# A change to a kernel

A Trainium2 kernel in raw Bass. Each change is traced through the code before it is run; then its result is given, and at the end why.

## The inputs

The reference program's inputs, by name, type and shape:

~~~text
x: float32 [16, 128, 128]
ctx_1024: float32 [16, 128, 128]
fside_BxS2_0: float32 [16, 128]
itok_BxS2_0_7: int32 [16, 128]
mask_BxS2_bf0: bool [16, 128]
L0_attn_w_qkv: float32 [128, 384]
L0_attn_w_out: float32 [128, 128]
L0_xattn_Wq: float32 [128, 128]
L0_xattn_Wk_b: float32 [8, 128, 128]
L0_xattn_Wv_b: float32 [8, 128, 128]
L0_xattn_Wo: float32 [128, 128]
L0_xattn_bo: float32 [128]
L0_ffn_in_proj_w: float32 [384, 128]
L0_ffn_in_proj_b: float32 [384]
L0_ffn_out_proj_w: float32 [128, 128]
L0_ffn_out_proj_b: float32 [128]
L0_ffn_ln1_g: float32 [128]
L0_ffn_ln1_b: float32 [128]
L0_ffn_ln2_g: float32 [128]
L0_ffn_ln2_b: float32 [128]
L0_ffn_wg: float32 [128, 8]
L0_ffn_w1: float32 [8, 128, 512]
L0_ffn_b1: float32 [8, 512]
L0_ffn_w2: float32 [8, 512, 128]
L0_ffn_b2: float32 [8, 128]
~~~

## The kernel

This version passes the check below. Parts that the changes do not touch are left out, as marked.

~~~python
import numpy as np
import concourse.bass as bass
from concourse import mybir
from contextlib import ExitStack
B, S, D = 16, 128, 128
H, HD = 16, 8
NBUCKET = 8
MH, MHD = 4, 32
E, FF = 8, 512
CAP = B * S // E
EPS = 1e-5
MASKED = float(2 ** 100)
QUADS = 4
T = 2 * B
PERIODS = range(-4, T + 6)
Y0_STATS, Y0_ROWS, Y0_TURN = 20, 21, 22
def live(t):
    return 0 <= t < T
SORT_TILES = 23
SORT_GROUP = 4
SORT_GROUPS = 6
SORT_FROM = 6
def sort_group(p):
    return p - SORT_FROM if 0 <= p - SORT_FROM < SORT_GROUPS else None
def tiles_of(i):
    return range(SORT_GROUP * i, min(SORT_GROUP * (i + 1), SORT_TILES))
def decoder_kernel(nc, x, ctx, fside, fsideT, itokT, pad, padT, w_qkv, w_out, wq, wkv, wo, bo,
# ... lines 28 to 31 left out
    ALU, ACT, AX = mybir.AluOpType, mybir.ActivationFunctionType, mybir.AxisListType
    FC = FF // 128
    nloads = [0]
    NPOS = S // B
    st = ExitStack()
    with st:
        def sb(name, shape, dt=f32):
            return st.enter_context(nc.sbuf_tensor(name, shape, dt))
        def sem(name):
            return st.enter_context(nc.semaphore(name))
        w_qkv_sb = sb("w_qkv_sb", [128, 3 * D])
        w_out_sb = sb("w_out_sb", [128, 2, D])
# ... lines 44 to 56 left out
        ident = sb("ident", [128, 128])
# ... lines 58 to 60 left out
        before = sb("before", [128, 128], bf16)
# ... lines 62 to 89 left out
        xn = sb("xn", [128, D])
        xnT = sb("xnT", [128, S])
# ... lines 92 to 103 left out
        ofT = sb("ofT", [128, S])
# ... lines 105 to 122 left out
        earlier = room[:, 6132:6196].rearrange("p (e f) -> p e f", e=NBUCKET)
# ... lines 124 to 145 left out
        def over_wkv(n, *dims):
            used[0] += n
            part = spare[:, used[0] - n:used[0]]
            return part.rearrange("p (a b) -> p a b", b=dims[0]) if dims else part
# ... lines 150 to 159 left out
        pick_bf = sb("pick_bf", [128, B, E], bf16)
        def kblk(rows, g, n):
            half = (kv_sb[rows, :, :].rearrange("p b n -> p (b n)"),
                    w1t_sb[rows, :, :, :].rearrange("p a b c -> p (a b c)"))[g // 8]\
                .rearrange("p (g j s) -> p g j s", g=B // 2, j=MH)
            return half[:, g % 8:g % 8 + n]
        ps = st.enter_context(nc.psum_tensor("ps", [128, 8, 512], f32))
        bank = [ps[:, i, :] for i in range(8)]
# ... lines 168 to 190 left out
        def bcast(v):
            return v.unsqueeze(2).broadcast_to([128, B, E])
        def group(g):
            return slice(32 * g, 32 * g + 32)
        def v_slots(t):
            pairs = vaug[:, t % 4, :, :].rearrange("p h c -> p (h c)").rearrange("p (m c) -> p m c", c=64)
            return bass.AP(pairs.tensor, pairs.offset, [list(pairs.ap[0]), [64, H // 2], [48, 2], [1, HD]])
        def keysT(t):
            return qk_sb[:, t % 4, 1, :]
        @block.sync
        def _(sp):
# ... lines 202 to 204 left out
            sp.dma_start(x_sb[:, 4:B, :], x[4:B].rearrange("b s d -> s b d")).then_inc(s["x_rest_in"], 16)
            sp.dma_start(w_out_sb[:, 0, :], w_out).then_inc(s["attn_w_in"], 16)
            sp.dma_start(ctx_sb[:, :, :], ctx.rearrange("b s d -> s b d")).then_inc(s["ctx_in"], 16)
            sp.wait_ge(s["zeros_ready"], 1)
# ... lines 209 to 214 left out
            sp.dma_start(wq_sb[:, :], wq).then_inc(s["xw_in"], 16)
            sp.dma_start(w_out_sb[:, 1, :], wo).then_inc(s["xw_in"], 16)
            sp.dma_start(bo_rows[:, :], bo.partition_broadcast(128)).then_inc(s["xw_in"], 16)
            loads = [(w1t_sb[:, :, :, :], w1t.rearrange("e (c p) d -> p e c d", p=128)),
# ... lines 219 to 230 left out
            def bucket_weights(i):
                for t in tiles_of(i):
                    e = sp.value_load(tile_bucket[0:1, t:t + 1], min_val=0, max_val=NBUCKET - 1)
                    sp.dma_start(wkv_sb[:, t % 8, :], wkv[bass.ds(e, 1), :, :].rearrange("o d n -> d (o n)"))\
                      .then_inc(wkv_in[i % 2], 16)
            def masks_to_rows(i):
                sp.wait_ge(s["xmask_ready"], 4 * i + 4)
                sp.wait_ge(s["xmaskT_ready"], 4 * i + 4)
                for a in range(2):
                    sp.dma_start(mask_rows[a, :, 4 * i:4 * i + 4, :], both_masks[:, a, 4 * i:4 * i + 4, :])\
                      .then_inc(s["masks_out"], 16)
            def masks_by_group(i):
                sp.wait_ge(s["masks_out"], 32 * i + 32)
                if i == 3:
                    for g in range(QUADS):
                        sp.wait_ge(sT_done[g], B + 4)
                for a in range(2):
                    rows = mask_rows[a, :, 4 * i:4 * i + 4, :].rearrange("(c r) b k -> r c (b k)", r=32)
                    for g in range(QUADS):
                        sp.dma_start(masks[i][group(g), a].rearrange("r c b k -> r c (b k)"), rows)\
                          .then_inc(masks_in[i], 16)
# ... lines 252 to 255 left out
            rows = ctx_sorted.rearrange("(t p) d -> p t d", p=128)
            sp.dma_start(srt[:, 0:SORT_GROUP, :], rows[:, 0:SORT_GROUP]).then_inc(s["sorted_in"], 16)
            sp.dma_start(srt[:, SORT_GROUP:SORT_TILES, :], rows[:, SORT_GROUP:]).then_inc(s["sorted_rest_in"], 16)
            for i in range(SORT_GROUPS):
                n = len(tiles_of(i))
                sp.wait_ge(s["kvs_copied"], 2 * i + 2)
                rows = kv_sorted[512 * i:512 * i + 128 * n].rearrange("(t p) n -> p t n", p=128)
                sp.dma_start(rows, kv_stage[:, i % 2, 0:n, :]).then_inc(kvs_stored[i % 2], 16)
                if i + 2 < SORT_GROUPS:
                    bucket_weights(i + 2)
# ... lines 266 to 283 left out
        def _(dve):
# ... lines 285 to 294 left out
            def negative_pick():
                dve.wait_ge(s["consts_in"], 48)
                dve.tensor_copy(negsel[:, :, :], heads[:, 1, :].unsqueeze(2).broadcast_to([128, QUADS, S]))\
                   .then_inc(s["ones_ready"], 1)
            def scale_wq():
                dve.wait_ge(s["wqkv_in"], 16)
                dve.tensor_scalar(w_qkv_sb[:, 0:D], w_qkv_sb[:, 0:D], HD ** -0.5, None, ALU.mult)\
                   .then_inc(s["wq_ready"], 1)
            def norm_stats(t):
                if t == 0:
                    dve.wait_ge(s["x_in"], 16)
                if t == 1:
                    dve.wait_ge(s["x_more_in"], 16)
                if t == 4:
                    dve.wait_ge(s["x_rest_in"], 16)
                if t >= B:
                    dve.wait_ge(s["resid_done"], t - B + 1)
                dve.bn_stats(stats[:, :], x_sb[:, t % B, :]).then_inc(s["bn_step"], 1)
            def norm_aggregate(t):
                dve.wait_ge(s["bn_step"], 2 * t + 1)
                if t >= 1:
                    dve.wait_ge(s["xn_ready"], t)
                dve.bn_aggr(mv[:, :], stats[:, :]).then_inc(s["bn_step"], 1)
            def norm_variance(t):
                dve.wait_ge(s["bn_step"], 2 * t + 2)
                if t >= 1:
                    dve.wait_ge(s["pow_done"], t)
                dve.tensor_scalar(veps[:, :], mv[:, 1:2], EPS, None, ALU.add).then_inc(s["veps_ready"], 1)
            def norm_rows(t):
                dve.wait_ge(s["pow_done"], t + 1)
                if t >= 1:
                    dve.wait_ge(s["xT_done"], t)
                dve.tensor_scalar(xn[:, :], x_sb[:, t % B, :], mv[:, 0:1], rstd[:, :],
                                  ALU.subtract, ALU.mult).then_inc(s["xn_ready"], 1)
            def spread(dst, rows):
                return dve.tensor_tensor(dst, rows.unsqueeze(1).broadcast_to([128, QUADS, S]),
                                         heads[:, 0, :].unsqueeze(2).broadcast_to([128, QUADS, S]), ALU.mult)
            def keys_by_head(t):
                if t == 0:
                    dve.wait_ge(s["consts_in"], 48)
                dve.wait_ge(s["qk_copied"], t + 1)
                if t >= 2:
                    dve.wait_ge(s["s_low"], 2 * t - 2)
                    dve.wait_ge(s["s_high"], 2 * t - 2)
                spread(kTm[:, t % 2, :, :], keysT(t)).then_inc(s["kTm_ready"], 1)
            def queries_by_head(t):
                dve.wait_ge(s["qk_copied"], t + 1)
                if t >= 2:
                    for g in range(QUADS):
                        dve.wait_ge(sT_done[g], t - 1)
                spread(qTm[:, t % 2, :, :], qk_sb[:, t % 4, 0, :]).then_inc(s["qTm_ready"], 1)
            def maxima(t):
                m4 = m_pad[:, :].rearrange("p (g c) -> p g c", c=32)
                if t >= 1:
                    dve.wait_ge(s["mT_done"], t)
                dve.wait_ge(s["s_low"], 2 * t + 2)
                dve.tensor_reduce(m4[:, 0:2, 0:QUADS], ps[:, 0:2, :].rearrange("p g (j k) -> p g j k", j=QUADS),
                                  AX.X, ALU.max).then_inc(s["max_low"], 1)
                dve.wait_ge(s["s_high"], 2 * t + 2)
                dve.tensor_reduce(m4[:, 2:4, 0:QUADS], ps[:, 2:4, :].rearrange("p g (j k) -> p g j k", j=QUADS),
                                  AX.X, ALU.max).then_inc(s["max_high"], 1)
            def divide(t):
                dve.wait_ge(s["oTT_done"], t + 1)
                o16 = bank[3][:, 0:2 * S].rearrange("p (h c) -> p h c", c=16)
                dve.reciprocal(rden[:, :], o16[:, :, HD]).then_inc(s["den_done"], 1)
                dve.wait_ge(s["den_done"], t + 1)
                if t >= 2:
                    dve.wait_ge(s["fT_done"], t - 1)
                dve.tensor_tensor(o_sb[:, t % 2, :].rearrange("p (h d) -> p h d", d=HD), o16[:, :, 0:HD],
                                  rden[:, :].unsqueeze(2).broadcast_to([128, H, HD]),
                                  ALU.mult).then_inc(s["o_ready"], 1)
            def residual(t):
                if t >= B:
                    dve.wait_ge(s["bo_added"], t - B + 1)
                dve.wait_ge(s["proj_done"], t + 1)
                rows = x_sb[:, t % B, :]
                dve.tensor_tensor(rows, rows, bank[2][:, 128:256], ALU.add).then_inc(s["resid_done"], 1)
            def bucket_hots():
                dve.wait_ge(s["sort_in"], 48)
                dve.tensor_copy(itok_f, itokT_i[:, :]).then_inc(s["sort_step"], 1)
                dve.wait_ge(s["sort_step"], 1)
                dve.tensor_tensor(hotT, itok_f.unsqueeze(2).broadcast_to([128, B, NBUCKET]),
                                  bucket_no.unsqueeze(1).broadcast_to([128, B, NBUCKET]), ALU.is_equal)\
                   .then_inc(s["counting"], 1)
                dve.wait_ge(s["counting"], 1)
                dve.tensor_reduce(over[:, :, 0], hotT.rearrange("p b e -> p e b"), AX.X, ALU.add)\
                   .then_inc(s["sort_step"], 1)
                dve.wait_ge(s["sort_step"], 2)
                dve.tensor_copy(bucket_sums, over[:, :, 0]).then_inc(s["counting"], 1)
            def bucket_slots():
                done = [2]
                def settle(ins):
                    done[0] += 1
                    ins.then_inc(s["sort_step"], 1)
                    dve.wait_ge(s["sort_step"], done[0])
                dve.wait_ge(s["counts_copied"], 1)
                settle(dve.tensor_tensor(over, counted[:, 128:136].unsqueeze(2).broadcast_to([128, NBUCKET, 16]),
                                         steps_of_128.unsqueeze(1).broadcast_to([128, NBUCKET, 16]), ALU.is_gt))
                settle(dve.tensor_reduce(ntiles, over, AX.X, ALU.add))
                settle(dve.tensor_tensor(earlier, ntiles.unsqueeze(1).broadcast_to([128, NBUCKET, NBUCKET]),
                                         before_e, ALU.mult))
                settle(dve.tensor_reduce(first, earlier, AX.X, ALU.add))
                settle(dve.tensor_tensor(beyond, first, ntiles, ALU.add))
                settle(dve.tensor_scalar(first, first, 128.0, None, ALU.mult))
                settle(dve.tensor_tensor(spot, counted[:, 0:128].rearrange("p (b e) -> p b e", e=NBUCKET),
                                         first.unsqueeze(1).broadcast_to([128, B, NBUCKET]), ALU.add))
                settle(dve.tensor_tensor(spot, spot, hotT, ALU.mult))
                settle(dve.tensor_reduce(slot_f, spot, AX.X, ALU.add))
                dve.tensor_copy(slot_i[:, :], slot_f).then_inc(s["slots_ready"], 1)
                settle(dve.tensor_tensor(passed, beyond.unsqueeze(1).broadcast_to([128, 24, NBUCKET]),
                                         tile_no.unsqueeze(2).broadcast_to([128, 24, NBUCKET]), ALU.is_le))
                settle(dve.tensor_reduce(bucket_f, passed, AX.X, ALU.add))
                dve.tensor_scalar(tile_bucket[:, :], bucket_f, float(NBUCKET - 1), None, ALU.min)\
                   .then_inc(s["buckets_ready"], 1)
            def pad_masks():
                dve.wait_ge(s["times_in"], 64)
                dve.tensor_scalar(negpad, pad_words[:, :, :].bitcast(mybir.dt.uint8), MASKED, -MASKED,
                                  ALU.mult, ALU.add).then_inc(s["negpad_ready"], 1)
                dve.tensor_scalar(negpadT[:, :], padT_words[:, :].bitcast(mybir.dt.uint8), MASKED, -MASKED,
                                  ALU.mult, ALU.add).then_inc(s["negpad_ready"], 1)
                dve.wait_ge(s["negpad_ready"], 2)
            def cross_masks(b):
                dve.scalar_tensor_tensor(xmask[:, b, :], tk[:, b, :], tq[:, b:b + 1], negpad[:, b, :],
                                         ALU.is_le, ALU.mult).then_inc(s["xmask_ready"], 1)
                dve.tensor_scalar(xmaskT[:, b, :], tk[:, b, :], tq[:, b:b + 1], negpadT[:, b:b + 1],
                                  ALU.is_ge, ALU.mult).then_inc(s["xmaskT_ready"], 1)
            def y0_stats(b):
                dve.wait_ge(s["resid_done"], B + b + 1)
                dve.bn_stats(st16[:, b, :], x_sb[:, b, :]).then_inc(s["st_step"], 1)
            def y0_variance(b):
                dve.wait_ge(s["st_step"], b + 1)
                dve.bn_aggr(mv16[:, b, :], st16[:, b, :]).then_inc(s["mv_step"], 1)
                dve.wait_ge(s["mv_step"], b + 1)
                dve.tensor_scalar(ve16[:, b:b + 1], mv16[:, b:b + 1, 1], EPS, None, ALU.add)\
                    .then_inc(s["ve_ready"], 1)
            def y0_rows(b):
                dve.wait_ge(s["rs_ready"], b + 1)
                dve.tensor_scalar(y0[:, b, :], x_sb[:, b, :], mv16[:, b, 0:1], rs16[:, b:b + 1],
                                  ALU.subtract, ALU.mult).then_inc(s["y0_ready"], 1)
            for p in PERIODS:
                if p == -1:
# ... lines 436 to 439 left out
                    norm_rows(3)
                if live(p + 1):
                    maxima(p + 1)
                if live(p + 2) and p != -1:
                    keys_by_head(p + 2)
                if live(p + 4) and p != -1:
# ... lines 446 to 485 left out
            for i in range(4):
# ... lines 487 to 489 left out
                for j in range(MH - 1):
                    rows = slice(MHD * j, MHD * (j + 1))
                    dve.tensor_scalar(kblk(rows, 4 * i, 4)[:, :, j, :], quad[2 * (i % 2) + 1][rows],
                                      inb_col[rows, 1:2], None, ALU.add).then_inc(s["k_ready"], 1)
            def mha_sum(n):
                dve.wait_ge(s["f_exped"], n + 1)
                dve.tensor_reduce(dsum[:, n, :], p_sb[:, (n // 4) % 2, n % 4, :, :], AX.X, ALU.add)\
                    .then_inc(s["f_sum"], 1)
                dve.wait_ge(s["f_sum"], n + 1)
                dve.reciprocal(drec[:, n, :], dsum[:, n, :]).then_inc(s["f_drec"], 1)
# ... lines 500 to 506 left out
            def z_stats(b, k):
                dve.wait_ge(s["z_ready"], B * k + b + 1)
                dve.bn_stats(st16[:, b, :], z16[:, b, :]).then_inc(s["st_step"], 1)
            def pair_variance(b, k):
                dve.wait_ge(s["st_step"], B * (k + 1) + b + 1)
                for a in (b - 1, b):
                    dve.bn_aggr(mv16[:, a, :], st16[:, a, :]).then_inc(s["mv_step"], 1)
                dve.wait_ge(s["mv_step"], B * (k + 1) + b + 1)
                dve.tensor_scalar(ve16[:, b - 1:b + 1], mv16[:, b - 1:b + 1, 1], EPS, None, ALU.add)\
                    .then_inc(s["ve_ready"], 1)
            def z_scaled(b, k, scale):
                dve.wait_ge(s["mv_step"], B * (k + 1) + b + 1)
                dve.scalar_tensor_tensor(z16[:, b, :], z16[:, b, :], mv16[:, b, 0:1], scale, ALU.subtract, ALU.mult)\
                   .then_inc(s["w_ready"], 1)
            def z_rows(b, k, bias, dst, done):
                dve.wait_ge(s["rs_ready"], B + k * (B // 2) + b // 2 + 1)
                dve.wait_ge(s["w_ready"], B * k + b + 1)
                dve.scalar_tensor_tensor(dst[:, b, :], z16[:, b, :], rs16[:, b:b + 1], bias, ALU.mult, ALU.add)\
                   .then_inc(s[done], 1)
# ... lines 526 to 541 left out
            def route(ins):
                routed[0] += 1
                ins.then_inc(s["route_step"], 1)
                dve.wait_ge(s["route_step"], routed[0])
# ... lines 546 to 562 left out
            for m in range(B + 5):
# ... lines 564 to 572 left out
                if 0 <= b < B:
                    dve.wait_ge(s["ffn_done"], b + 1)
                    dve.scalar_tensor_tensor(z16[:, b, :], bank[4 + b % 4][:, 0:D], gate[:, b:b + 1], y1[:, b, :],
                                             ALU.mult, ALU.add).then_inc(s["z_ready"], 1)
                if m >= 5:
                    z_rows(m - 5, 1, x_sb[:, m - 5, :], y0, "out_rows")
# ... lines 579 to 585 left out
        def _(pool):
            pool.wait_ge(s["ones_ready"], 2)
            def norm_power(t):
                pool.wait_ge(s["veps_ready"], t + 1)
                if t >= 1:
                    pool.wait_ge(s["xn_ready"], t)
                pool.tensor_tensor(rstd[:, :], veps[:, :], minus_half[:, :], ALU.pow)\
                    .then_inc(s["pow_done"], 1)
            def scatter_ctx(b):
                if b == 0:
                    pool.wait_ge(s["ctx_in"], 16)
                    pool.wait_ge(s["zero_rows"], 16)
                    pool.wait_ge(s["slots_ready"], 1)
                pool.indirect_dma_start(ctx_sorted[:, :], bass.IndirectOffsetOnAxis(slot_i[:, b:b + 1], 0),
                                        ctx_sb[:, b, :], None).then_inc(s["scattered"], 16)
            def gather_kv(b):
                if b == 0:
                    for done in kvs_stored:
                        pool.wait_ge(done, 8 * SORT_GROUPS)
                pool.indirect_dma_start(kv_sb[:, b, :], None, kv_sorted[:, :],
                                        bass.IndirectOffsetOnAxis(slot_i[:, b:b + 1], 0)).then_inc(kv_in[b // 2], 16)
            def v_place(t):
                pool.wait_ge(kv_in[(t - B) // 2], 32)
                pool.wait_ge(s["pv_done"], t - 2)
                pool.tensor_copy(v_slots(t), kv_sb[:, t - B, D:2 * D].rearrange("p (m w d) -> p m w d", w=2, d=HD))\
                    .then_inc(s["v_placed"], 1)
            def add_bo(t):
                if t == B:
                    pool.wait_ge(s["xw_in"], 48)
                pool.wait_ge(s["xn_ready"], t + 1)
                rows = x_sb[:, t % B, :]
                pool.tensor_tensor(rows, rows, bo_rows[:, :], ALU.add).then_inc(s["bo_added"], 1)
            def y0_power(b):
                pool.wait_ge(s["ve_ready"], b + 1)
                pool.tensor_tensor(rs16[:, b:b + 1], ve16[:, b:b + 1], half16[:, b:b + 1], ALU.pow)\
                    .then_inc(s["rs_ready"], 1)
            for p in PERIODS:
                if live(p + 4):
                    norm_power(p + 4)
                if 0 <= p - Y0_STATS < B:
                    y0_power(p - Y0_STATS)
                if 0 <= p < 5:
                    for b in range(3 * p + min(p, 1), 3 * p + 4):
                        scatter_ctx(b)
                if SORT_FROM + SORT_GROUPS <= p < SORT_FROM + SORT_GROUPS + 8:
# ... lines 631 to 644 left out
            pool.tensor_tensor(x_sb[:, :, :], x_sb[:, :, :], ln_rows[:, 3, :].unsqueeze(1).broadcast_to([128, B, D]),
                               ALU.add).then_inc(s["xb_ready"], 1)
            pool.wait_ge(s["f_xT_done"], B)
            pool.tensor_tensor(y0, y0, ob_rows[:, :].unsqueeze(1).broadcast_to([128, B, D]), ALU.add)\
                .then_inc(s["y0_biased"], 1)
            for n in range(B):
# ... lines 651 to 653 left out
                                   ALU.mult)\
                    .then_inc(s["f_divided"], 1)
            def powers(k):
                for i in range(B // 2):
                    pool.wait_ge(s["ve_ready"], B + k * (B // 2) + i + 1)
                    pool.tensor_tensor(rs16[:, 2 * i:2 * i + 2], ve16[:, 2 * i:2 * i + 2], half16[:, 0:2], ALU.pow)\
                        .then_inc(s["rs_ready"], 1)
            powers(0)
            pool.wait_ge(s["crep_copied"], 1)
            pool.wait_ge(s["f_pT_done"], B)
            pool.tensor_tensor(cblk, crep[:, :].unsqueeze(1).broadcast_to([128, B, D]),
                               batchof[:, :].unsqueeze(2).broadcast_to([128, B, D]), ALU.mult)\
                                   .then_inc(s["cblk_ready"], 1)
            powers(1)
        @block.scalar
        def _(act):
            def turn_xn(t):
                act.wait_ge(s["xT_done"], t + 1)
                if t >= 4:
                    act.wait_ge(s["pv_done"], t - 3)
                if t >= 1:
                    act.wait_ge(s["qkv_done"], t)
                act.copy(xnT[:, :], bank[6 if t == 2 else 1][:, 256:384]).then_inc(s["xnT_copied"], 1)
            def turn_max(t):
                act.wait_ge(s["mT_done"], t + 1)
                if t >= 1:
                    for g in range(QUADS):
                        act.wait_ge(sT_done[g], t)
                act.copy(mT[:, :], bank[0][:, 0:128]).then_inc(s["mT_copied"], 1)
            def turn_heads(t):
                act.wait_ge(s["fT_done"], t + 1)
                if t >= 1:
                    act.wait_ge(s["proj_done"], t)
                act.copy(ofT[:, :], bank[2][:, 0:128]).then_inc(s["fT_copied"], 1)
            def exp_group(t, g):
                act.wait_ge(sT_done[g], t + 1)
                if g == 0 and t >= 2:
                    act.wait_ge(s["pv_done"], t - 1)
                act.activation(pT[:, t % 2, g, :, :], quad[4 + g], ACT.Exp).then_inc(s["exped"], 1)
            def copy_heads(t):
                act.wait_ge(s["pv_done"], t + 1)
                if t >= 2:
                    act.wait_ge(s["oTT_done"], t - 1)
                act.copy(oT[:, t % 2, :], bank[1][:, 0:2 * S]).then_inc(s["oT_copied"], 1)
            def copy_qk(t):
                act.wait_ge(s["qkv_done"], t + 1)
                if t >= 4:
                    act.wait_ge(s["qTm_ready"], t - 3)
                    act.wait_ge(s["kTm_ready"], t - 3)
                act.copy(qk_sb[:, t % 4, :, :], bank[5][:, 0:2 * S].rearrange("p (a k) -> p a k", a=2))\
                   .then_inc(s["qk_copied"], 1)
            def place_v(t):
                if t == 0:
                    act.wait_ge(s["ones_ready"], 7)
                if t >= 4:
                    act.wait_ge(s["pv_done"], t - 3)
                act.copy(v_slots(t), bank[5][:, 2 * S:3 * S].rearrange("p (m w d) -> p m w d", w=2, d=HD))\
                   .then_inc(s["v_copied"], 1)
            def copy_counts():
                act.wait_ge(s["counts_done"], 1)
                act.copy(counted, bank[7][:, 0:136]).then_inc(s["counts_copied"], 1)
            def copy_sorted(i):
                n = len(tiles_of(i))
                act.wait_ge(s["srtT_done"], i + 1)
                if i >= 1:
                    act.wait_ge(s["kvs_done"], 2 * i)
                act.copy(srtT[:, 0:n, :], quad[4][:, 0:n, :]).then_inc(s["srtT_copied"], 1)
            def kvs_copy(i):
                if i >= 2:
                    act.wait_ge(kvs_stored[i % 2], 16 * (i // 2))
                act.wait_ge(s["kvs_done"], 2 * i + 1)
                act.copy(kv_stage[:, i % 2, 0:2, :], bank[6].rearrange("p (t n) -> p t n", t=2))\
                   .then_inc(s["kvs_copied"], 1)
                act.wait_ge(s["kvs_done"], 2 * i + 2)
                n = len(tiles_of(i)) - 2
                act.copy(kv_stage[:, i % 2, 2:2 + n, :], bank[7].rearrange("p (t n) -> p t n", t=2)[:, 0:n])\
                   .then_inc(s["kvs_copied"], 1)
            def expert_copy(i):
                act.wait_ge(s["m_done"], i + 1)
                act.copy(mexp[:, 2 * i:2 * i + 2, :], quad[7][:, 0:2, :]).then_inc(s["m_copied"], 1)
            def y0T_copy(b):
                act.wait_ge(s["f_xT_done"], b + 1)
                act.copy(y0T.rearrange("p g (b j) -> p g b j", j=NPOS)[:, :, b, :],
                         bank[4][:, 0:128].rearrange("p (g j) -> p g j", j=NPOS)).then_inc(s["f_xT_copied"], 1)
            act.dma_start(ident[:, :], c_ident).then_inc(s["ident_in"], 16)
            act.dma_start(itokT_i[:, :], itokT).then_inc(s["sort_in"], 16)
            act.dma_start(sort_c[:, :], c_sort).then_inc(s["sort_in"], 16)
            act.dma_start(before[:, :], c_before).then_inc(s["sort_in"], 16)
            act.dma_start(heads[:, :, :], c_heads).then_inc(s["consts_in"], 16)
            act.dma_start(causal[:, :, :, :], c_causal).then_inc(s["consts_in"], 16)
            act.dma_start(ident_bf[:, :], c_ident_bf).then_inc(s["consts_in"], 16)
            for p in PERIODS:
                if live(p):
                    exp_group(p, 0)
                    exp_group(p, 1)
                if live(p - 1):
                    copy_heads(p - 1)
                if live(p - 3):
                    turn_heads(p - 3)
                if live(p + 3) and p != -1:
                    turn_xn(p + 3)
                if live(p + 1):
                    turn_max(p + 1)
                if sort_group(p) is not None:
                    copy_sorted(sort_group(p))
                if live(p):
                    exp_group(p, 2)
                    exp_group(p, 3)
                if live(p + 3) and p != -1:
                    copy_qk(p + 3)
                    if p + 3 < B:
                        place_v(p + 3)
                if p == -2:
                    copy_counts()
                    turn_xn(2)
                    copy_qk(2)
                    place_v(2)
                if sort_group(p) is not None:
                    kvs_copy(sort_group(p))
# ... lines 773 to 778 left out
            for i in range(4):
                act.wait_ge(s["qk_done"], 2 * i + 1)
                act.activation(qT[:, 4 * i:4 * i + 4, :], quad[2 * (i % 2)], ACT.Identity, bias=inb_col[:, 0:1])\
                   .then_inc(s["qT_ready"], 1)
                rows = slice(MHD * (MH - 1), MHD * MH)
                act.wait_ge(s["qk_done"], 2 * i + 2)
                if i % 2 == 0:
                    act.wait_ge(s["kblk_zeroed"], i // 2 + 1)
                act.activation(kblk(rows, 4 * i, 4)[:, :, MH - 1, :], quad[2 * (i % 2) + 1][rows], ACT.Identity,
                               bias=inb_col[rows, 1:2]).then_inc(s["k_last_ready"], 1)
                act.wait_ge(s["v_done"], i + 1)
                act.copy(vM[:, 4 * i:4 * i + 4, :], quad[4 + i]).then_inc(s["v_ready"], 1)
            for m in range(B + 4):
                if m < B:
# ... lines 793 to 798 left out
                if 0 <= n < B:
                    act.wait_ge(s["f_pT_done"], n + 1)
                    if n >= 8:
                        act.wait_ge(s["f_pv_done"], n - 7)
                    act.copy(pT[:, (n // 4) % 2, n % 4, :, :], quad[4 + n % 2]).then_inc(s["f_pT_copied"], 1)
                n = m - 4
                if n >= 0 and n % 4 == 3:
                    i = n // 4
                    act.wait_ge(s["f_pv_done"], n + 1)
# ... lines 808 to 811 left out
            for b in range(B):
                act.wait_ge(s["y1T_done"], b + 1)
                act.copy(y1T[:, b, :], bank[4 + b % 2][:, 0:128]).then_inc(s["y1T_copied"], 1)
                if b in (1, 9):
                    half = b // 9
                    act.wait_ge(s["cb_done"], half + 1)
                    act.copy(b1w2[0:E, 4 * half:4 * half + 4, :], quad[7 - 4 * half][0:E])\
                        .then_inc(s["b1w2_ready"], 1)
                if b == 12:
                    act.wait_ge(s["crep_done"], 1)
                    act.copy(crep[:, :], bank[7][:, 0:128]).then_inc(s["crep_copied"], 1)
            act.wait_ge(s["shifted"], 1)
            act.activation(lg[:, :, :], r_a[:, :, :], ACT.Exp).then_inc(s["gexp_ready"], 1)
            act.wait_ge(s["keptT_done"], 1)
            act.copy(keptT_bf[:, :], bank[4][:, 0:128]).then_inc(s["keptT_copied"], 1)
            act.copy(keptT[:, :], bank[4][:, 0:128]).then_inc(s["keptT_copied"], 1)
        @block.tensor
        def _(pe):
            pe.wait_ge(s["ident_in"], 16)
            def turn_max(t):
                pe.wait_ge(s["max_low"], t + 1)
                pe.wait_ge(s["max_high"], t + 1)
                pe.transpose(bank[0][:, 0:128], m_pad[:, :], ident[:, :]).then_inc(s["mT_done"], 1)
            def turn_xn(t):
                pe.wait_ge(s["xn_ready"], t + 1)
                if t >= 3:
                    pe.wait_ge(s["max_low"], t - 1)
                elif t == 1:
                    pe.wait_ge(s["xnT_copied"], t)
                pe.transpose(bank[6 if t == 2 else 1][:, 256:384], xn[:, :], ident[:, :]).then_inc(s["xT_done"], 1)
            def turn_o(t):
                pe.wait_ge(s["oT_copied"], t + 1)
                pe.wait_ge(s["max_high"], min(t + 4, T))
                if t >= 1:
                    pe.wait_ge(s["o_ready"], t)
                for i in range(2):
                    mm = pe.transpose(bank[3][:, S * i:S * (i + 1)], oT[:, t % 2, S * i:S * (i + 1)], ident[:, :])
                mm.then_inc(s["oTT_done"], 1)
            def turn_heads(t):
                pe.wait_ge(s["o_ready"], t + 1)
                if t >= 1:
                    pe.wait_ge(s["resid_done"], t)
                pe.transpose(bank[2][:, 0:128], o_sb[:, t % 2, :], ident[:, :]).then_inc(s["fT_done"], 1)
            def causal_tiles(first, side):
                for c in range(QUADS):
                    for g in range(QUADS):
                        pe.matmul(quad[first + g][32 * c:32 * c + 32], ident_bf[group(g), group(g)],
                                  causal[group(g), side, c, :].unsqueeze(1).broadcast_to([32, QUADS, S]),
                                  start=True, stop=False, skip_group_check=True)
            def cross_tiles(first, side, b):
                for c in range(QUADS):
                    for g in range(QUADS):
                        pe.matmul(quad[first + g][32 * c:32 * c + 32], ident_bf[group(g), group(g)],
                                  masks[b // 4][group(g), side, c, b % 4, :].unsqueeze(1).broadcast_to([32, QUADS, S]),
                                  start=True, stop=False, skip_group_check=True)
            def scores_by_key(t):
                pe.wait_ge(s["qTm_ready"], t + 1)
                if t >= 1:
                    pe.wait_ge(s["exped"], 4 * t)
                if sort_group(t - 1) is not None:
                    pe.wait_ge(s["srtT_copied"], sort_group(t - 1) + 1)
                pe.wait_ge(s["qk_copied"], min(t + 3, T))
                pe.wait_ge(s["v_copied"], min(t + 3, B))
                if t == 0:
                    pe.wait_ge(s["counts_copied"], 1)
                if sort_group(t - 1) is not None:
                    pe.wait_ge(s["kvs_copied"], 2 * sort_group(t - 1) + 2)
                if t > T - 3:
                    pe.wait_ge(s["m_copied"], t - (T - 3))
                if t > Y0_TURN:
                    pe.wait_ge(s["f_xT_copied"], t - Y0_TURN)
                if t < B:
                    causal_tiles(4, 1)
                else:
                    cross_tiles(4, 1, t - B)
                for g in range(QUADS):
                    pe.matmul(quad[4 + g], keysT(t)[group(g)], qTm[group(g), t % 2, :, :],
                              start=False, stop=False, skip_group_check=True)
            def less_max(t):
                pe.wait_ge(s["mT_copied"], t + 1)
                if t == 0:
                    pe.wait_ge(s["ones_ready"], 8)
                for j in range(QUADS):
                    for g in range(QUADS):
                        mm = pe.matmul(quad[4 + g][:, j, :], negsel[group(g), j, :], mT[group(g), :],
                                       start=False, stop=True, skip_group_check=True)
                        if j == QUADS - 1:
                            mm.then_inc(sT_done[g], 1)
            def scores_by_query(t):
                pe.wait_ge(s["kTm_ready"], t + 1)
                if t == 0:
                    pe.wait_ge(s["consts_in"], 48)
                if t >= B:
                    pe.wait_ge(masks_in[(t - B) // 4], 128)
                for g in (0, 1, 3, 2):
                    if g == 0 and t >= 1:
                        pe.wait_ge(s["mT_copied"], t)
                    if g == 1:
                        pe.wait_ge(s["xnT_copied"], min(t + 2, T))
                        if t >= 3:
                            pe.wait_ge(s["oT_copied"], t - 2)
                    if g == 3 and t >= 4:
                        pe.wait_ge(s["o_ready"], t - 3)
                    if g == 2 and t >= 5:
                        pe.wait_ge(s["resid_done"], t - 4)
                if t < B:
                    causal_tiles(0, 0)
                else:
                    cross_tiles(0, 0, t - B)
                for g in range(QUADS):
                    pe.matmul(quad[g], qk_sb[group(g), t % 4, 0, :], kTm[group(g), t % 2, :, :],
                              start=False, stop=True, skip_group_check=True)\
                      .then_inc(s["s_low" if g < 2 else "s_high"], 1)
            def weighted_sum(t):
                pe.wait_ge(s["max_low"], min(t + 3, T))
                pe.wait_ge(s["exped"], 4 * t + 4)
                if t < B:
                    pe.wait_ge(s["v_copied"], t + 1)
                else:
                    pe.wait_ge(s["v_placed"], t - B + 1)
                if t >= 1:
                    pe.wait_ge(s["oT_copied"], t)
                for i in range(2):
                    for w in range(2):
                        for c in range(QUADS):
                            h = 8 * i + 2 * c + w
                            mm = pe.matmul(quad[1][32 * c:32 * c + 32, i, :], vaug[:, t % 4, h, :],
                                           pT[:, t % 2, h // 4, h % 4, :], start=(w == 0), stop=(w == 1),
                                           skip_group_check=True)
                mm.then_inc(s["pv_done"], 1)
            def project_qkv(t):
                pe.wait_ge(s["xnT_copied"], t + 1)
                if t >= 3:
                    pe.wait_ge(s["exped"], 4 * (t - 3) + 2)
                elif t >= 1:
                    pe.wait_ge(s["qk_copied"], t)
                    pe.wait_ge(s["v_copied"], t)
                if t % B == 0:
                    pe.wait_ge(s["wq_ready"], t // B + 1)
                if t < B:
                    for a in range(2):
                        pe.matmul(quad[5][:, a, :], w_qkv_sb[:, a * D:(a + 1) * D], xnT[:, :], start=True, stop=True)
                    mm = pe.matmul(quad[5][:, 2, :], xnT[:, :], w_qkv_sb[:, 2 * D:3 * D], start=True, stop=True)
                else:
                    pe.matmul(quad[5][:, 0, :], wq_sb[:, :], xnT[:, :], start=True, stop=True)
                    pe.wait_ge(kv_in[(t - B) // 2], 32)
                    mm = pe.transpose(quad[5][:, 1, :], kv_sb[:, t - B, 0:D], ident[:, :])
                mm.then_inc(s["qkv_done"], 1)
            def project_out(t):
                pe.wait_ge(s["fT_copied"], t + 1)
                if t == 0:
                    pe.wait_ge(s["attn_w_in"], 16)
                if t == B:
                    pe.wait_ge(s["xw_in"], 48)
                pe.matmul(bank[2][:, 128:256], ofT[:, :], w_out_sb[:, t // B, :], start=True, stop=True)\
                  .then_inc(s["proj_done"], 1)
            def count_buckets():
                pe.wait_ge(s["counting"], 2)
                pe.wait_ge(s["sort_in"], 48)
                pe.wait_ge(s["ones_ready"], 3)
                hots = hotT.rearrange("p b e -> p (b e)")
                pe.matmul(bank[7][:, 0:128], before[:, :], hots, start=True, stop=False, skip_group_check=True)
                for k in range(1, B):
                    pe.matmul(bank[7][:, k * NBUCKET:128], ones_bf[:, :], hots[:, 0:128 - k * NBUCKET],
                              start=False, stop=(k == B - 1), skip_group_check=True)
                pe.matmul(bank[7][:, 128:136], ones_bf[:, :], bucket_sums, start=True, stop=True,
                          skip_group_check=True).then_inc(s["counts_done"], 1)
            def turn_sorted(i):
                if i == 0:
                    pe.wait_ge(s["sorted_in"], 16)
                if i == 1:
                    pe.wait_ge(s["sorted_rest_in"], 16)
                pe.wait_ge(s["exped"], 4 * (i + SORT_FROM) + 1)
                for a, t in enumerate(tiles_of(i)):
                    mm = pe.transpose(quad[4][:, a, :], srt[:, t, :], ident[:, :])
                mm.then_inc(s["srtT_done"], 1)
            def sorted_kv(i, p):
                pe.wait_ge(s["srtT_copied"], i + 1)
                tiles = tiles_of(i)
                pe.wait_ge(wkv_in[i % 2], 16 * sum(len(tiles_of(n)) for n in range(i % 2, i + 1, 2)))
                for a, t in enumerate(tiles):
                    if a % 2 == 0:
                        pe.wait_ge(s["exped"], 4 * p + 3 + a // 2)
                    mm = pe.matmul(bank[6 + a // 2][:, (a % 2) * 2 * D:(a % 2 + 1) * 2 * D], srtT[:, a, :],
                                   wkv_sb[:, t % 8, :], start=True, stop=True)
                    if a % 2 or t == SORT_TILES - 1:
                        mm.then_inc(s["kvs_done"], 1)
            def experts(i, p):
                if i == 0:
                    pe.wait_ge(s["ffn_w_in"], 16 * nloads[0])
                else:
                    pe.wait_ge(s["m_copied"], i)
                pe.wait_ge(s["exped"], min(4 * p + 4, 4 * T))
                for e in range(2 * i, 2 * i + 2):
                    for c in range(FC):
                        mm = pe.matmul(quad[7][:, e % 2, :], w1t_sb[:, e, c, :], w2_sb[:, e, c, :],
                                       start=(c == 0), stop=(c == FC - 1))
                mm.then_inc(s["m_done"], 1)
            def y0T_turn(b, p):
                pe.wait_ge(s["y0_ready"], b + 1)
                pe.wait_ge(s["exped"], min(4 * p + 1, 4 * T))
                if b >= 1:
                    pe.wait_ge(s["f_xT_copied"], b)
                pe.transpose(bank[4][:, 0:128], y0[:, b, :], ident[:, :]).then_inc(s["f_xT_done"], 1)
            for p in PERIODS:
                if live(p):
                    scores_by_key(p)
                    less_max(p)
                if live(p + 3) and p != -1:
                    turn_xn(p + 3)
                if live(p - 1):
                    weighted_sum(p - 1)
                if live(p - 2):
                    turn_o(p - 2)
                if live(p - 3):
                    turn_heads(p - 3)
                if live(p + 1):
                    turn_max(p + 1)
                if sort_group(p) is not None:
                    turn_sorted(sort_group(p))
                if live(p - 3):
                    project_out(p - 3)
                if live(p + 3) and p != -1:
                    project_qkv(p + 3)
                if p == -2:
                    count_buckets()
                    turn_xn(2)
                if sort_group(p) is not None:
                    sorted_kv(sort_group(p), p)
                if T - 3 <= p < T + 1:
                    experts(p - (T - 3), p)
                if 0 <= p - Y0_TURN < B:
                    y0T_turn(p - Y0_TURN, p)
                if live(p + 2):
                    scores_by_query(p + 2)
                if p == -2:
                    project_qkv(2)
            pe.wait_ge(s["f_xT_copied"], B)
            pe.wait_ge(s["m_copied"], 4)
            pe.wait_ge(s["w_ffq_ready"], 2)
            pe.wait_ge(s["oT_copied"], T)
            pe.wait_ge(s["resid_done"], T)
            pe.wait_ge(s["o_ready"], T)
            pe.wait_ge(s["mT_copied"], T)
            pe.wait_ge(s["exped"], 4 * T)
            for i in range(4):
                if i >= 2:
# ... lines 1059 to 1061 left out
                for a in range(2):
                    pe.matmul(bank[2 * (i % 2) + a], inw_sb[:, a * D:(a + 1) * D], y0T[:, 4 * i:4 * i + 4, :],
                              start=True, stop=True).then_inc(s["qk_done"], 1)
                for g in range(4 * i, 4 * i + 4):
                    mm = pe.matmul(quad[4 + i][:, g % 4, :], y0T[:, g, :], inw_sb[:, 2 * D:3 * D],
                                   start=True, stop=True)
                mm.then_inc(s["v_done"], 1)
            pe.wait_ge(s["qT_ready"], 4)
# ... lines 1070 to 1072 left out
            for m in range(B + 4):
                if m < B:
                    if m >= 4:
                        pe.wait_ge(s["f_exped"], m - 3)
                    pe.matmul(quad[m % 4], ident_bf[:, :], samepos[:, :].unsqueeze(1).broadcast_to([128, QUADS, 128]),
                              start=True, stop=False, skip_group_check=True)
                    pe.matmul(quad[m % 4], qT[:, m, :], kblk(slice(0, 128), m, 1)[:, 0], start=False, stop=True,
                              skip_group_check=True).then_inc(s["f_s_done"], 1)
                n = m - 3
                if 0 <= n < B:
# ... lines 1083 to 1085 left out
                    for r in range(QUADS):
                        mm = pe.transpose(quad[4 + n % 2][:, r, :], p_sb[:, (n // 4) % 2, n % 4, r, :], ident[:, :])
                    mm.then_inc(s["f_pT_done"], 1)
                n = m - 4
                if n >= 0:
# ... lines 1091 to 1094 left out
                    for j in range(MH):
                        mm = pe.matmul(quad[6 + i % 2][MHD * j:MHD * (j + 1), n % 4, :],
                                       vM[:, n, MHD * j:MHD * (j + 1)], pT[:, i % 2, n % 4, j, :],
                                       start=True, stop=True, skip_group_check=True)
                    mm.then_inc(s["f_pv_done"], 1)
            pe.wait_ge(s["aT_ready"], 4)
            for m in range(B + 6):
                if m < B:
                    if m >= 3:
                        pe.wait_ge(s["z_ready"], m - 2)
                    pe.matmul(bank[m % 3][:, 0:D], aT[:, m, :], ow_sb[:, :], start=True, stop=True)\
                      .then_inc(s["f_proj_done"], 1)
                if m % 2 == 0 and m < 4 * FC:
                    half, c = divmod(m // 2, FC)
                    mm = pe.matmul(quad[7 - 4 * half][0:E], b1t_sb[:, c, :], w2_sb[:, 4 * half:4 * half + 4, c, :],
# ... lines 1110 to 1120 left out
                if 0 <= b < B:
                    if b >= 2:
                        pe.wait_ge(s["y1T_copied"], b - 1)
                    pe.wait_ge(s["y1_ready"], b + 1)
                    pe.transpose(bank[4 + b % 2][:, 0:128], y1[:, b, :], ident[:, :]).then_inc(s["y1T_done"], 1)
                b = m - 6
                if b >= 0:
# ... lines 1128 to 1163 left out
def kernel(**inputs):
# ... lines 1165 to 1213 left out
    rows = _np.eye(E)[:, None, None, :] * _np.eye(E)[:, :, None, None]
    rows = _np.concatenate([rows, rows.sum(axis=1, keepdims=True)], axis=1)
# ... lines 1216 to 1218 left out
    args = {k: nc.dram_tensor(k, v.shape, _mybir.dt.from_np(v.dtype), kind="ExternalInput").ap()
            for k, v in arrays.items()}
    out = nc.dram_tensor("out", (B, S, D), _mybir.dt.float32, kind="ExternalOutput").ap()
    ctx_sorted = nc.dram_tensor("ctx_sorted", (SORT_TILES * S, D), _mybir.dt.float32, kind="Internal").ap()
    kv_sorted = nc.dram_tensor("kv_sorted", (SORT_TILES * S, 2 * D), _mybir.dt.float32, kind="Internal").ap()
    mask_rows = nc.dram_tensor("mask_rows", (2, S, B, S), _mybir.dt.bfloat16, kind="Internal").ap()
# ... lines 1225 to 1228 left out
~~~

## The check

Each version is built for the chip and then run in the instruction-level simulator with its race detector on. The run must end, and the outputs must be finite and agree with the reference within bounds. A version can fail by a data race, a semaphore race, a deadlock, NaN or inf, wrong values, a read of memory that it has not written, or a refusal by the build. The simulator fills memory that was never written with NaN and refuses most reads of bytes that still belong to an earlier tile.

## Change 1, to the kernel above

~~~diff
--- before.py
+++ after.py
@@ -368,7 +368,7 @@
                     dve.wait_ge(s["bo_added"], t - B + 1)
                 dve.wait_ge(s["proj_done"], t + 1)
                 rows = x_sb[:, t % B, :]
-                dve.tensor_tensor(rows, rows, bank[2][:, 128:256], ALU.add).then_inc(s["resid_done"], 1)
+                dve.tensor_tensor(rows, rows, bank[5][:, 384:512], ALU.add).then_inc(s["resid_done"], 1)
             def bucket_hots():
                 dve.wait_ge(s["sort_in"], 48)
                 dve.tensor_copy(itok_f, itokT_i[:, :]).then_inc(s["sort_step"], 1)
@@ -669,11 +669,9 @@
         def _(act):
             def turn_xn(t):
                 act.wait_ge(s["xT_done"], t + 1)
-                if t >= 4:
-                    act.wait_ge(s["pv_done"], t - 3)
                 if t >= 1:
                     act.wait_ge(s["qkv_done"], t)
-                act.copy(xnT[:, :], bank[6 if t == 2 else 1][:, 256:384]).then_inc(s["xnT_copied"], 1)
+                act.copy(xnT[:, :], bank[6 if t == 2 else 0][:, 128:256]).then_inc(s["xnT_copied"], 1)
             def turn_max(t):
                 act.wait_ge(s["mT_done"], t + 1)
                 if t >= 1:
@@ -697,6 +695,8 @@
                 act.copy(oT[:, t % 2, :], bank[1][:, 0:2 * S]).then_inc(s["oT_copied"], 1)
             def copy_qk(t):
                 act.wait_ge(s["qkv_done"], t + 1)
+                if t >= 6:
+                    act.wait_ge(s["resid_done"], t - 5)
                 if t >= 4:
                     act.wait_ge(s["qTm_ready"], t - 3)
                     act.wait_ge(s["kTm_ready"], t - 3)
@@ -745,13 +745,14 @@
             for p in PERIODS:
                 if live(p):
                     exp_group(p, 0)
+                if live(p + 3) and p != -1:
+                    turn_xn(p + 3)
+                if live(p):
                     exp_group(p, 1)
                 if live(p - 1):
                     copy_heads(p - 1)
                 if live(p - 3):
                     turn_heads(p - 3)
-                if live(p + 3) and p != -1:
-                    turn_xn(p + 3)
                 if live(p + 1):
                     turn_max(p + 1)
                 if sort_group(p) is not None:
@@ -831,6 +832,7 @@
             def turn_max(t):
                 pe.wait_ge(s["max_low"], t + 1)
                 pe.wait_ge(s["max_high"], t + 1)
+                pe.wait_ge(s["xnT_copied"], min(t + 3, T))
                 pe.transpose(bank[0][:, 0:128], m_pad[:, :], ident[:, :]).then_inc(s["mT_done"], 1)
             def turn_xn(t):
                 pe.wait_ge(s["xn_ready"], t + 1)
@@ -838,7 +840,7 @@
                     pe.wait_ge(s["max_low"], t - 1)
                 elif t == 1:
                     pe.wait_ge(s["xnT_copied"], t)
-                pe.transpose(bank[6 if t == 2 else 1][:, 256:384], xn[:, :], ident[:, :]).then_inc(s["xT_done"], 1)
+                pe.transpose(bank[6 if t == 2 else 0][:, 128:256], xn[:, :], ident[:, :]).then_inc(s["xT_done"], 1)
             def turn_o(t):
                 pe.wait_ge(s["oT_copied"], t + 1)
                 pe.wait_ge(s["max_high"], min(t + 4, T))
@@ -850,7 +852,7 @@
             def turn_heads(t):
                 pe.wait_ge(s["o_ready"], t + 1)
                 if t >= 1:
-                    pe.wait_ge(s["resid_done"], t)
+                    pe.wait_ge(s["fT_copied"], t)
                 pe.transpose(bank[2][:, 0:128], o_sb[:, t % 2, :], ident[:, :]).then_inc(s["fT_done"], 1)
             def causal_tiles(first, side):
                 for c in range(QUADS):
@@ -870,6 +872,8 @@
                     pe.wait_ge(s["exped"], 4 * t)
                 if sort_group(t - 1) is not None:
                     pe.wait_ge(s["srtT_copied"], sort_group(t - 1) + 1)
+                if t >= 4:
+                    pe.wait_ge(s["resid_done"], t - 3)
                 pe.wait_ge(s["qk_copied"], min(t + 3, T))
                 pe.wait_ge(s["v_copied"], min(t + 3, B))
                 if t == 0:
@@ -905,15 +909,14 @@
                     pe.wait_ge(masks_in[(t - B) // 4], 128)
                 for g in (0, 1, 3, 2):
                     if g == 0 and t >= 1:
+                        pe.wait_ge(s["xnT_copied"], min(t + 2, T))
                         pe.wait_ge(s["mT_copied"], t)
-                    if g == 1:
-                        pe.wait_ge(s["xnT_copied"], min(t + 2, T))
-                        if t >= 3:
-                            pe.wait_ge(s["oT_copied"], t - 2)
+                    if g == 1 and t >= 3:
+                        pe.wait_ge(s["oT_copied"], t - 2)
                     if g == 3 and t >= 4:
                         pe.wait_ge(s["o_ready"], t - 3)
                     if g == 2 and t >= 5:
-                        pe.wait_ge(s["resid_done"], t - 4)
+                        pe.wait_ge(s["fT_copied"], t - 4)
                 if t < B:
                     causal_tiles(0, 0)
                 else:
@@ -963,7 +966,10 @@
                     pe.wait_ge(s["attn_w_in"], 16)
                 if t == B:
                     pe.wait_ge(s["xw_in"], 48)
-                pe.matmul(bank[2][:, 128:256], ofT[:, :], w_out_sb[:, t // B, :], start=True, stop=True)\
+                pe.wait_ge(s["exped"], min(4 * t + 14, 4 * T))
+                if t >= 1:
+                    pe.wait_ge(s["resid_done"], t)
+                pe.matmul(bank[5][:, 384:512], ofT[:, :], w_out_sb[:, t // B, :], start=True, stop=True)\
                   .then_inc(s["proj_done"], 1)
             def count_buckets():
                 pe.wait_ge(s["counting"], 2)
@@ -1029,10 +1035,10 @@
                     turn_max(p + 1)
                 if sort_group(p) is not None:
                     turn_sorted(sort_group(p))
+                if live(p + 3) and p != -1:
+                    project_qkv(p + 3)
                 if live(p - 3):
                     project_out(p - 3)
-                if live(p + 3) and p != -1:
-                    project_qkv(p + 3)
                 if p == -2:
                     count_buckets()
                     turn_xn(2)
~~~

### Trace

1. Hunks in order.
 - `residual` reads `bank[5][:, 384:512]` instead of `bank[2][:, 128:256]`.
 - ACT `turn_xn` loses its `pv_done` wait and reads `bank[0][:, 128:256]` (bank 6 for t=2).
 - `copy_qk` gains `resid_done` >= t-5 for t>=6.
 - On ACT, `turn_xn(p+3)` moves between `exp_group(p, 0)` and `exp_group(p, 1)`.
 - PE `turn_max` gains `xnT_copied` >= min(t+3,T); PE `turn_xn` writes bank 0.
 - PE `turn_heads` waits on `fT_copied` instead of `resid_done`.
 - `scores_by_key` gains `resid_done` >= t-3 for t>=4.
 - `scores_by_query` moves its `xnT_copied` wait under g==0 and t>=1, and uses `fT_copied` for bank 2.
 - `project_out` writes bank 5, with waits on `exped` and `resid_done`.
 - In the PE loop, `project_qkv(p+3)` now precedes `project_out(p-3)`.

2. Operands and addresses. `project_qkv` fills `quad[5][:, 0..2]`, columns 0:384, so 384:512 is disjoint. In bank 0, the maxima transpose holds 0:128 and the new one 128:256. Writer and reader use the same expression `6 if t == 2 else 0`. The DVE add has one PSUM input and one SBUF input, which the Trainium skill's PSUM page allows (at most one tensor input from PSUM). All the new matmul outputs are 128 fp32 columns inside one bank.

3. Can `project_out(p-3)` meet an ACT read of bank 5? Three ACT readers exist in the periods.
 - `exp_group(p, 1)`: with t=p-3, `min(4 * t + 14, 4 * T)` is 4p+2, the count after group 1 of period p. At t=28 it is 126 = 4*31+2; at t=29 it is capped to 128.
 - `place_v(p+2)` and `copy_qk(p+2)`: PE waited for both in `scores_by_key(p)`, by `qk_copied` >= min(p+3,T) and `v_copied` >= min(p+3,B).
 - `copy_qk(p+3)`: `project_qkv(p+3)` now signals before `project_out(p-3)` is issued, so this read could overlap. The new wait is `resid_done` >= (p+3)-5 = p-2, which needs `residual(p-3)` and hence `project_out(p-3)`. At p=3, t=6 and the wait is 1: the first projection is covered. `place_v(p+3)` comes after it on ACT's FIFO.
 All three reads are ordered.

4. Can `residual(p-3)` on DVE collide in bank 5? The PSUM page says that even two engines reading one bank and quadrant collide. It begins after `proj_done` p-2. ACT's next reader is `copy_qk(p+3)`, ordered by step 3. The next PE writer is `scores_by_key(p+1)`, whose wait is `resid_done` >= (p+1)-3 = p-2. Between them PE touches banks 6 and 7 (`sorted_kv`), 7 (`experts`), 4 (`y0T_turn`) and 0 to 3. Tail p=29 to 31: no `copy_qk`, but exp group 1 of p+1 follows `scores_by_key(p+1)`, or does not exist. After the loop PE has `pe.wait_ge(s["resid_done"], T)` before the reuse of bank 5.

5. Accumulation bits in bank 5. A start matmul clears the whole bank's bits on the 32-partition quadrants that it writes. `scores_by_key` and `less_max` finish accumulating before `project_qkv` and `project_out`, in PE order, and these are single start/stop matmuls or a transpose. Nothing open is cleared. The same holds in bank 0, where the scores group is complete and reduced before the transpose: `turn_xn(p+3)` waits `max_low` >= p+2, which is `maxima(p+1)`.

6. Bank 0 at the start. t=0 (p=-3) writes it; t=1 (p=-2) waits `xnT_copied` 1. Then `scores_by_query(0)` at p=-2 writes bank 0, and the moved wait now skips t=0. Is the read of t=1's transpose finished? `project_qkv(1)`, earlier in the same PE period, waits `xnT_copied` >= 2. It is. `turn_xn(2)` uses bank 6, and `project_qkv(2)` waits for its copy.
 p=-1: `turn_max(0)` waits `xnT_copied` 3, met by the ACT call at p=-2. `scores_by_query(1)` waits 3 and `mT_copied` 1. p=0: `turn_xn(3)` waits `max_low` 2.

7. Bank 0 in a middle period, p=10. `turn_xn(13)` writes after `max_low` 12; the earlier `scores_by_query(11)` waited `mT_copied` 11, which includes the read of `turn_max(10)`. PE's `turn_max(11)` waits `xnT_copied` 14, that is, ACT's copy of 13. `scores_by_query(12)` waits 14 and `mT_copied` 12. `maxima(12)` waits for those scores, so no DVE read overlaps an ACT read. Last: `turn_xn(31)` at p=28; the minimum with T serves `turn_max(29..31)`.

8. The removed `pv_done` wait in ACT `turn_xn`: what else did it order? It kept that ACT read of bank 1 clear of `weighted_sum` writing bank 1. Bank 1 no longer holds the transpose. `copy_heads` keeps its own `pv_done` wait, and reuse of `xnT` is guarded by `qkv_done` >= t.

9. Bank 2. `turn_heads(p-3)` writes 0:128 after the previous copy (`fT_copied` >= p-3). `turn_o(p-2)` ahead of it waited `max_high` min(p+2,T), so DVE's reduction of banks 2 and 3 is over. `scores_by_query(p+2)` waits `fT_copied` >= p-2, the copy of `turn_heads(p-3)`; at t=5 that is 1. `ofT` is still guarded by `proj_done` in ACT. No other reader of the projection result in the old columns is printed.

10. Deadlock, ACT move. In period p ACT waits, before exp group 1, for `xT_done` p+4. PE reaches it after `less_max(p)`, which needs ACT's `turn_max(p)` from period p-1, and after `max_low` p+2, from scores of period p-1. `qkv_done` p+3 also belongs to p-1. None needs exp group 1 of p. Then `turn_max(p+1)` on PE waits for that ACT copy, already ahead of ACT's `turn_max(p+1)`.

11. Deadlock, residual waits. Chain at p=10: PE `project_qkv(13)` (`exped` 42), `project_out(7)` (`exped` 42, `fT_copied` 8), DVE `residual(7)`, ACT `copy_qk(13)`, PE `scores_by_key(11)` (`qk_copied` 14). It closes only if DVE, before `residual(7)`, needs `copy_qk(13)`. `keys_by_head(12)` needs `qk_copied` 13, from `copy_qk(12)`.
 The DVE call order is partly left out, but the passing kernel's `scores_by_query(12)` needed `resid_done` 8, and `maxima(12)` follows that. `queries_by_head(13)` needs `sT_done` 12, from `less_max(11)`, also after those scores on PE. So `residual(7)` already preceded both. Likewise `scores_by_key(10)` needs `residual(6)`, which the earlier `scores_by_query(11)` required before. Pool's `add_bo` feeds residuals under the same older constraint.

12. Semaphores: each new wait is on a counter that rises in one engine's order by 1, with monotone thresholds, and no clear is printed.

13. Weighing. Every printed ordering closes. The riskiest access is `residual` reading bank 5 near ACT's `copy_qk(p+3)`; `act.wait_ge(s["resid_done"], t - 5)` orders it, and `pe.wait_ge(s["resid_done"], t - 3)` orders the next writer. The remaining risk is the unseen DVE call order. The forecast is a pass.

Verdict before the run: it passes the check (chance of passing: 88 in 100).

### Result

The version passed the check. It also gave the right result on a Trainium2 chip.

## Why change 1 passed

A near version failed with a data race:

~~~text
PsumBankConflict: PSUM bank conflict (core 0): Activation READ(ps) and the earlier DVE READ(ps) both use PSUM bank 5, partitions 0-31, and nothing orders them: the earlier instruction is DVE instruction #83 and engine Activation is only synchronized with DVE instructions through #76.
Prior Instruction I-693 : DVE TensorTensor wait:S[proj_done]>=1 out=[dt.float32@x_sb_set:[[2048, 128], [1, 128]]] in=[dt.float32@x_sb_set:[[2048, 128], [1, 128]], dt.float32@ps_set+2944:[[4096, 128], [1, 128]]] op=AluOpType.add  update:S[resid_done]++1
[cut]
~~~

From that version to this one:

~~~diff
--- before.py
+++ after.py
@@ -697,5 +697,5 @@
                 act.wait_ge(s["qkv_done"], t + 1)
                 if t >= 6:
-                    act.wait_ge(s["proj_done"], t - 5)
+                    act.wait_ge(s["resid_done"], t - 5)
                 if t >= 4:
                     act.wait_ge(s["qTm_ready"], t - 3)
~~~

The easiest place to break is bank 5 while DVE drains the moved projection. In period p, PE issues `project_qkv(p+3)` and then `project_out(p-3)`. ACT's `copy_qk(p+3)` therefore becomes ready just as `residual(p-3)` reads columns 384:512. The PSUM page decides the case: two engines in one bank and quadrant collide even as two reads and on disjoint columns. The simulator message applies the same rule.

The line that keeps it right is `act.wait_ge(s["resid_done"], t - 5)`. At p=3, `copy_qk(6)` waits for 1, the increment made by `residual(0)`; `place_v(6)` follows on ACT's FIFO.

The near version waited there on `proj_done`, which shows only that PE wrote the bank, not that DVE has read it. Its message names DVE I-693, with `wait:S[proj_done]>=1`, reading `ps_set+2944`. Since 5 × 512 + 384 = 2944, that is `residual(0)`. The Activation read is likely `copy_qk(6)`; the printed part gives no id for it. ACT was ordered with DVE only through #76, short of #83.

On the other side, `scores_by_key(p+1)` waits for `resid_done` p-2 before it rewrites the bank. In bank 0, the waits on `xnT_copied`, `max_low` and `mT_copied` keep the moved transpose apart from scores and maxima.

The trace in hindsight. The forecast was right. Steps 3 and 4 decided it: the wait for p-2 in `copy_qk(p+3)` orders PE's write and DVE's read before ACT's read, and the near version's race is the absence of the second half. The numbers recount: 4p+2 from 4(p-3)+14, 126 at t=28, `resid_done` 8 and `qk_copied` 14 at t=11. Step 11 rested partly on the left-out DVE call order, inferring from the old `scores_by_query(12)` wait that `residual(7)` came early enough; the passing run settles that doubt about deadlock. The result on the chip was right as well.

To carry over. When a PSUM result moves into a bank that another engine also reads, check that this engine waits for the drain (here `resid_done`), not just for the producing matmul (`proj_done`). Two reads on disjoint columns of one bank and quadrant still collide.
